# A change to a kernel

A Trainium2 kernel in raw Bass. Each change is traced through the code before it is run; then its result is given, and at the end why.

## The inputs

The reference program's inputs, by name, type and shape:

~~~text
x: float32 [12500, 128]
src: int32 [212500]
dst: int32 [212500]
edge_weight: float32 [212500]
L0_gnn_W1: float32 [128, 128]
L0_gnn_att_src1: float32 [4, 32]
L0_gnn_att_dst1: float32 [4, 32]
L0_gnn_bias1: float32 [128]
L0_gnn_W2: float32 [128, 128]
L0_gnn_att_src2: float32 [4, 32]
L0_gnn_att_dst2: float32 [4, 32]
L0_gnn_bias2: float32 [128]
L1_gnn_Wm: float32 [257, 128]
L1_gnn_bm: float32 [128]
L1_gnn_W1: float32 [256, 128]
L1_gnn_b1: float32 [128]
L1_gnn_W2: float32 [128, 128]
L1_gnn_b2: float32 [128]
~~~

## The kernel

This version passes the check below. Parts that the changes do not touch are left out, as marked.

~~~python
import itertools
from contextlib import ExitStack
import concourse.bass as bass
from concourse import mybir
F32 = mybir.dt.float32
I32 = mybir.dt.int32
ALU = mybir.AluOpType
ACT = mybir.ActivationFunctionType
AX_X = mybir.AxisListType.X
ENG = mybir.EngineType
P = 128
HID = 128
HEADS = 4
HD = HID // HEADS
N_NODES = 12500
N_EDGES = 212500
NT = -(-N_NODES // P)
N_PAD = NT * P
LAST_ROWS = N_NODES - (NT - 1) * P
CB = 32
NB = 52
# ... lines 22 to 24 left out
SC = 4
NS = CB // SC
RING = 5
HW = HD + 1
TW = HEADS * HW
RW = TW + 2 * HEADS
AW = TW + HEADS
QS = 4
UQ = 9
US = UQ * QS
UP = 2 * UQ
SPARE = 24
NQ = NB * UQ + SPARE
UNITS = -(-NQ // UQ)
LAST_Q = NQ - (UNITS - 1) * UQ
NJ = 2048
JB = NJ // P
XW = P + 2
XR = 8
KQ = 32
STEPS = 10
GT = 4
NG = -(-NT // GT)
NH = NT // 2
PARTS = [(0, 32), (32, 64), (64, NT)]
# ... lines 50 to 53 left out
assert KB * P == NCH and KB <= KQ and HEADS * CB == P and NH * 2 == NT
assert UNITS == NB + 3 and LAST_Q == 6 and NJ >= NQ * QS and NH == NB - 3
def due(value):
    return not isinstance(value, int) or value > 0
# ... lines 58 to 64 left out
        body(b, b % RING, b // RING)
def before(r, it):
    return (r - 1, it) if r else (RING - 1, it - 1)
def quads_of(u):
    return LAST_Q if isinstance(u, int) and u == UNITS - 1 else UQ
def tiles_of(g):
    return min(GT, NT - g * GT)
def window(j):
    starts = [c + QS * (c // CB) for c in range(NCH)]
    lo = sum(f + NT - 1 <= j * P for f in starts)
    return lo, max(sum(f <= j * P + P - 1 for f in starts), lo + 1)
FIRST_COLS = {"WT": HID, "att": 2 * HEADS, "Wx": RW}
REST_COLS = {"WT": HID, "att": 2 * HEADS, "Wx": RW, "Wz": HID, "WdT": HID, "U1z": HID, "U1a": HID, "U2": HID, "cols": 8, "bias2": HID, "b2": HID}
def columns(widths, name):
    at = sum(w for n, w in itertools.takewhile(lambda e: e[0] != name, widths.items()))
    return slice(at, at + widths[name])
def gnn_program(nc, x, xt, dst_rows, dst_ends, dst_last, d_idx, d_ew, first, rest, out):
    with ExitStack() as ctx:
        def sb(name, shape, dt=F32):
            return ctx.enter_context(nc.sbuf_tensor(name, shape, dt))
        def sem(name):
            return ctx.enter_context(nc.semaphore(name))
        def sems(name, n):
            return [sem(f"{name}{i}") for i in range(n)]
        def dram(name, shape, dt=F32):
            return nc.dram_tensor(name, shape, dt).ap()
        ctx.enter_context(nc.allow_non_contiguous_dma(reason="small index and weight layouts"))
        table = [dram(f"table{l}", [N_PAD, TW]) for l in range(2)]
        ztable = dram("ztable", [N_PAD, HID])
        zrow = dram("zrow", [N_PAD, HID])
        zt = dram("zt", [P, N_PAD])
        zh = dram("zh", [P, N_PAD])
        has_row = dram("has_row", [NT, P])
        d_neg = dram("d_neg", [NCH, P + 1])
        d_goes = dram("d_goes", [NB, 2, CB + 1])
        d_drel = dram("d_drel", [NJ, P])
        d_nd = dram("d_nd", [2, P, NJ])
        d_tbl = dram("d_tbl", [4, NJ], I32)
        G = sb("G", [P, RING, CB, RW])
        acc = sb("acc", [P, NT, AW])
        isend = sb("isend", [P, NCH])
        idx = sb("idx", [P, RING, CB], I32)
# ... lines 107 to 113 stand in the diff
        st = sb("st", [P, 3, QS, P])
        ch = sb("ch", [P, 8, P])
        m_end = sb("m_end", [P, CB + 1])
        s_end = sb("s_end", [P, CB + 1])
        ends_t = sb("ends_t", [P, 4, CB])
        kcol = sb("kcol", [P, 1])
        kx = sb("kx", [1, 2, HEADS])
        adst = sb("adst", [P, NT, 2 * HEADS])
        es = sb("es", [P, NT, HEADS])
        has = sb("has", [P, P])
        ident = sb("ident", [P, P])
        iota_row = sb("iota_row", [P, P])
        neg_p = sb("neg_p", [P, 1])
        one_col = sb("one_col", [P, 1])
        eps = sb("eps", [P, 1])
        zeros = sb("zeros", [1, 512])
        jval = sb("jval", [P, JB])
        c_first = sb("c_first", [P, sum(FIRST_COLS.values())])
        c_rest = sb("c_rest", [P, sum(REST_COLS.values())])
        WT, att, Wx = ([c_first[:, columns(FIRST_COLS, n)], c_rest[:, columns(REST_COLS, n)]] for n in ("WT", "att", "Wx"))
        Wz, WdT, U1z, U1a, U2s, wcols, bias2b, b2b = (c_rest[:, columns(REST_COLS, n)] for n in
                                                      ("Wz", "WdT", "U1z", "U1a", "U2", "cols", "bias2", "b2"))
        b1c, bias1c, wwc, bmc, bmu = (wcols[:, n:n + 1] for n in range(5))
        WdU = sb("WdU", [P, HID])
        accf = acc[:, :, :].rearrange("p t f -> p (t f)")
        Gf = G[:, :, :, :].rearrange("p a c f -> p (a c f)")
        adf = adst[:, :, :].rearrange("p t f -> p (t f)")
        Uc, Ec, Lc, LRc, Fc, RVc, MEc, XC = (ch[:, n, :] for n in range(8))
        ET, MT = Uc, Lc
        L_rows, R_rows, F_cols, R_cols = (ends_t[:, n, :] for n in range(4))
        ST = ch[:, :, :].rearrange("p (a n) f -> p a (n f)", a=2)
        node_buf = Gf[:, 2 * CB * RW:4 * CB * RW]
        def nb_part(at, n, w):
            return node_buf[:, at:at + n * GT * w].rearrange("p (n t f) -> p n t f", n=n, t=GT)
        xin = node_buf[:, 0:XR * GT * P].rearrange("p (n f) -> p n f", n=XR)
        own = nb_part(0, 3, TW)
        xg = nb_part(3 * GT * TW, 3, HID)
        O = nb_part(3 * GT * (TW + HID), 3, HID)
        XT = node_buf[:, 5120:6144].rearrange("p (n f) -> p n f", n=2)
        HT = nb_part(6144, 4, RW)
        zb_in = nb_part(0, 3, HID)
        OF = nb_part(3072, 4, HID)
# ... lines 156 to 176 left out
        ends_i = room(0, 2 * NCH).bitcast(I32).rearrange("p (a c) -> p a c", a=2)
        rows_i = room(2 * NCH, KB * XW).bitcast(I32).rearrange("p (k f) -> p k f", k=KB)
        last_i = room(5024, NCH).bitcast(I32)
# ... lines 180 to 188 left out
        tbl_i = accf[0:4 * JB, 2048:2048 + P].bitcast(I32)
        goes_s = accf[0:2 * KQ, 2304:2304 + P // CB * (CB + 1)].rearrange("p (n c) -> p n c", c=CB + 1)
        high = Gf[:, 4 * CB * RW:5 * CB * RW]
        got_i = high[:, 0:JB * XW].bitcast(I32).rearrange("p (j f) -> p j f", j=JB)
# ... lines 193 to 202 left out
        W_bank = bS + X_bank
        pads, consts, dve_step = sem("pads"), sem("consts"), sem("dve_step")
        in_last, in_rows, in_ends, in_first, in_rest = sem("in_last"), sem("in_rows"), sem("in_ends"), sem("in_first"), sem("in_rest")
        attw, attw_used = sem("attw"), sem("attw_used")
        neg_made, neg_out, goes_made, goes_out = sem("neg_made"), sem("neg_out"), sem("goes_made"), sem("goes_out")
        tp, tp_used = sem("tp"), sem("tp_used")
        cj_made, grow_in, drel_made, drel_out, nd_out = (sem("cj_made"), sem("grow_in"), sem("drel_made"), sem("drel_out"),
                                                         sems("nd_out", 3))
        tbl_out = sem("tbl_out")
        gathered, idx_in = sems("gathered", RING), sems("idx_in", RING)
        mask_in, sel_in, exp_in = sems("mask_in", RING), sems("sel_in", RING), sems("exp_in", RING)
        xr_in = sems("xr_in", 3)
        st_abs, st_made, ex_done = sem("st_abs"), sem("st_made"), sem("ex_done")
        a_read, mend_made, x_made = sem("a_read"), sem("mend_made"), sem("x_made")
        exps, v_made, chain = sem("exps"), sem("v_made"), sem("chain")
        s_abs, s_made, sel_done, acc_step = sem("s_abs"), sem("s_made"), sem("sel_done"), sem("acc_step")
        step_in, v_turned, v_added, scanned, s_turned, r_made = (sems("step_in", 4), sem("v_turned"), sem("v_added"), sem("scanned"),
                                                                 sem("s_turned"), sem("r_made"))
        zt_got, zh_ps, zh_step, zh_out = sem("zt_got"), sem("zh_ps"), sem("zh_step"), sem("zh_out")
        xin_in = sems("xin_in", XR)
        own_in, x_turned, xt_made, y_made, ht_made, pooled = sems("own_in", 3), sem("x_turned"), sem("xt_made"), sem("y_made"), sem("ht_made"), sem("pooled")
        stored = sems("stored", 4)
        wx_made, w_exp, al_made, own_made, o_made = sem("wx_made"), sem("w_exp"), sem("al_made"), sem("own_made"), sem("o_made")
        ln_in, ln_std, ln_made, zt_out, zb_out = sem("ln_in"), sem("ln_std"), sem("ln_made"), sems("zt_out", 2), sems("zb_out", 2)
        has_ps, has_made, has_out = sem("has_ps"), sem("has_made"), sem("has_out")
        f_turned, f_xt = sem("f_turned"), sem("f_xt")
        fin_in, f_zb, f_hps, f_h, f_relu, f_ops, f_o, f_std_in, f_std, f_norm, f_y = (
            sems("fin_in", 3), sem("f_zb"), sem("f_hps"), sem("f_h"), sem("f_relu"), sem("f_ops"), sem("f_o"),
            sem("f_std_in"), sem("f_std"), sem("f_norm"), sem("f_y"))
        out_stored = sems("out_stored", 4)
        def heads(v, w=HW):
            return v.rearrange("p (h f) -> p h f", h=HEADS)
        B_OF = [11, 11, 10, 10, 10]
        U_OF = [11] * RING
        block = ctx.enter_context(nc.Block())
        def landed(l, r, it):
            return it + 1 + l * B_OF[r]
        def unit_landed(l, r, it):
            return it + 1 + l * U_OF[r]
        def quad(l, u, i):
            return l * NQ + UQ * u + i
        def onehots(r, i):
# ... lines 245 to 250 stand in the diff
            return (0, 5 * NQ, 10 * NQ)[l]
        def acc_done(l, u, i, n):
            return acc_before(l) + (5 if l < 2 else 4) * (UQ * u + i) + n
        def groups_after(q):
            return () if q < 7 or q == 22 else (q - 7,) if q < 22 else (15,)
        def part_of(g):
            return 0 if g < 8 else 1 if g < 16 else 2
        def table_rows(t, g, w=None):
            rows = t[g * GT * P:(g * GT + tiles_of(g)) * P, :]
            return rows.rearrange("(t p) f -> p t f", p=P)
        def sync_program(sp):
            def x_load(g):
                if g >= XR:
                    sp.wait_ge(y_made, 2 * (g - XR + 1))
                sp.dma_start(xin[:, g % XR], xt[g]).then_inc(xin_in[g % XR], 16)
            def table_store(phase, to, g):
                n, w = tiles_of(g), TW if phase < 2 else HID
                if phase == 1:
                    sp.wait_ge(pooled, g + 1)
                else:
                    sp.wait_ge(ht_made, phase * NH + min(2 * g + 2, NH))
                sp.dma_start(table_rows(to, g), HT[:, g % 4, 0:n, 0:w]).then_inc(stored[g % 4], 16)
            def idx_load(l, b, r, it):
                done = 512 * (landed(l, r, it) - 1)
                if due(done):
                    sp.wait_ge(gathered[r], done)
                    sp.nop(nofuse=True)
                sp.dma_start(idx[:, r, :], d_idx[b]).then_inc(idx_in[r], 16)
            sp.dma_start(last_i, dst_last.rearrange("(a n) -> a n", a=1).to_broadcast([P, NCH])).then_inc(in_last, 16)
            for g in range(4):
                x_load(g)
            sp.dma_start(rows_i, dst_rows.rearrange("(k q) f -> q k f", q=P)).then_inc(in_rows, 16)
            for g in range(4, XR):
                x_load(g)
            for r in range(RING):
                idx_load(0, r, r, 0)
            for g in range(NG):
                if g + XR < NG:
                    x_load(g + XR)
                table_store(0, table[0], g)
                if g == 16:
                    sp.wait_ge(neg_made, 1)
                    sp.dma_start(d_neg.rearrange("(k q) f -> q k f", q=P), neg).then_inc(neg_out, 16)
            sp.wait_ge(drel_made, 1)
            sp.dma_start(d_drel.rearrange("(j p) f -> p j f", p=P), drel).then_inc(drel_out, 16)
            sp.wait_ge(tp_used, 1)
            goes_to = d_goes.rearrange("(k n) a c -> a k n c", n=P // CB)
            for a in range(2):
                sp.dma_start(goes_to[a], goes_s[a * KQ:a * KQ + KB]).then_inc(goes_out, 16)
            sp.wait_ge(tp_used, 2)
            sp.dma_start(d_tbl.rearrange("k (j f) -> (k j) f", f=P), tbl_i).then_inc(tbl_out, 16)
            def slot_stores():
                for n in range(8):
                    sp.wait_ge(tp_used, 2 + n + 1)
                    sp.dma_start(d_nd[n // 4, :, n % 4 * 512:n % 4 * 512 + 512], Sf[n % 3]).then_inc(nd_out[n % 3], 16)
                for n in range(3):
                    sp.wait_ge(nd_out[n], 48 if n < 2 else 32)
            def mask_load(l, b, r, it):
                free = l * NB + b - 1
                if due(free):
                    sp.wait_ge(mend_made, free)
                    sp.nop(nofuse=True)
                rows = d_neg[bass.ds(b * CB, CB), :]
                for h in range(HEADS):
                    sp.dma_start(nm[h * CB:(h + 1) * CB, r % 3, :], rows).then_inc(mask_in[r], 16)
                sp.dma_start(goes[:, r % 3].rearrange("p a c -> p (a c)"),
                             d_goes.rearrange("b a c -> b (a c)")[bass.ds(b, 1), :].to_broadcast([P, 2 * (CB + 1)])).then_inc(mask_in[r], 16)
            def sel_load(l, u, r, it):
                free = acc_done(l, u - RING, 8, 5 if l < 2 else 4) if not isinstance(u, int) or u >= RING else acc_before(l)
                if due(free):
                    sp.wait_ge(acc_step, free)
                    sp.nop(nofuse=True)
                n = quads_of(u) * QS
                sp.dma_start(regs_sel[:, r, :, 0:n], d_tbl[0:2, bass.ds(u * US, n)].rearrange("(a k) n -> a k n", a=1)).then_inc(sel_in[r], 16)
                sp.dma_start(nd[:, r, 0:n], d_nd[l // 2, :, bass.ds(u * US, n)]).then_inc(sel_in[r], 16)
            def exp_load(l, u, r, it):
                free = quad(l, u - 4, 0) if not isinstance(u, int) or u >= RING else quad(l, 0, 0)
                if due(free):
# ... lines 329 to 335 stand in the diff
                    if due(free):
                        sp.wait_ge(st_abs, free)
                        sp.nop(nofuse=True)
                    rows = d_drel.rearrange("(q s) f -> q (s f)", s=QS)[bass.ds(u * UQ + i, 1)]
                    sp.dma_start(xrf[i % 3], rows.to_broadcast([P, QS * P])).then_inc(xr_in[i % 3], 16)
            def gat_loads(l):
                if l == 0:
                    sp.wait_ge(drel_out, 16)
                    sp.wait_ge(tbl_out, 16)
                exp_load(l, 0, 0, 0)
                drel_load(l, 0, 0, 3)
                if l == 0:
                    sp.wait_ge(neg_out, 16)
                    sp.wait_ge(goes_out, 32)
                mask_load(l, 0, 0, 0)
                if l == 0:
                    slot_stores()
                exp_load(l, 1, 1, 0)
                drel_load(l, 0, 3, UQ)
                mask_load(l, 1, 1, 0)
                for u in range(2):
                    sel_load(l, u, u, 0)
                for u in range(1, 4):
                    drel_load(l, u, 0, 5)
                    exp_load(l, u + 1, u + 1, 0)
                    drel_load(l, u, 5, UQ)
                def body(b, r, it):
                    if not isinstance(b, int) or b + 4 < UNITS:
                        drel_load(l, b + 4, 0, 3)
                    if not isinstance(b, int) or b + RING < UNITS:
                        exp_load(l, b + RING, r, it + 1)
                    sel_load(l, b + 2, (r + 2) % RING, it + (r + 2) // RING)
                    if not isinstance(b, int) or b + 4 < UNITS:
                        drel_load(l, b + 4, 3, 5)
                    if not isinstance(b, int) or b + 2 < NB:
                        mask_load(l, b + 2, (r + 2) % RING, it + (r + 2) // RING)
                    if not isinstance(b, int) or b + 4 < UNITS:
                        drel_load(l, b + 4, 5, 7)
                    if not isinstance(b, int) or b + RING < NB:
                        idx_load(l, b + RING, r, it + 1)
                    if not isinstance(b, int) or b + 4 < UNITS:
                        drel_load(l, b + 4, 7, UQ)
# ... lines 378 to 380 left out
            def own_load(phase, g):
# ... lines 382 to 385 left out
                if phase == 2:
                    if g < NG - 1:
                        sp.dma_start(xg[:, g % 3], x[g * GT * P:(g + 1) * GT * P, :].rearrange("(t p) f -> p t f", p=P)).then_inc(own_in[g % 3], 32)
                    else:
                        full = (NT - 1) * P
# ... lines 391 to 397 left out
            def node_loads(phase):
# ... lines 399 to 411 left out
                if phase == 2:
                    sp.wait_ge(has_made, 1)
                    sp.dma_start(has_row, has_t[0:NT, :]).then_inc(has_out, 16)
# ... lines 415 to 419 left out
            def max_loads():
                l = 2
                def step_load(b, st_):
# ... lines 423 to 426 left out
                    sp.dma_start(ebuf[k], d_ew.rearrange("(s f) -> s f", f=SC * P)[bass.ds(n, 1)].to_broadcast([P, SC * P])).then_inc(step_in[k], 16)
                    rows = d_neg[bass.ds(n * SC, SC), 0:P].unsqueeze(0).to_broadcast([P, SC, P])
                    sp.dma_start(mbuf[k].rearrange("p (c f) -> p c f", c=SC), rows).then_inc(step_in[k], 16)
                def body(b, r, it):
                    for st_ in range(NS):
                        step_load(b, st_)
                        if st_ == 3:
                            sel_load(l, b + 1, (r + 1) % RING, it + (r + 1) // RING)
                            if not isinstance(b, int) or b + RING < NB:
                                idx_load(l, b + RING, r, it + 1)
                    if not isinstance(b, int) or 1 <= b <= NH:
# ... lines 438 to 440 left out
                        sp.dma_start(zt_in, zt[:, bass.ds((b - 1) * 2 * P, 2 * P)]).then_inc(zt_got, 16)
                        hr = has_row.rearrange("(h t) p -> h (t p)", t=2)[bass.ds(b - 1, 1)]
                        sp.dma_start(has_b, hr.to_broadcast([P, 2 * P])).then_inc(zt_got, 16)
                        if due(b - 1):
                            sp.dma_start(zh[:, bass.ds((b - 2) * 2 * P, 2 * P)], zh_o).then_inc(zh_out, 16)
# ... lines 446 to 451 left out
            def final_loads():
# ... lines 453 to 464 left out
                def store(g):
# ... lines 466 to 468 left out
                    else:
                        full = (NT - 1) * P
# ... lines 471 to 485 left out
        def pool_program(pool):
# ... lines 487 to 492 left out
            pool.iota(gs[:, 2, 0:NB], [[UQ, NB]], base=0, channel_multiplier=0, allow_small_or_imprecise_dtypes=True).then_inc(consts, 1)
# ... lines 494 to 497 left out
            def node_tables(g):
                n, w = tiles_of(g), g * GT
                rows = HT[:, g % 4, 0:n]
                pool.wait_ge(ht_made, NH + min(2 * g + 2, NH))
                cols = rows[:, :, 0:TW].rearrange("p t (h f) -> p t h f", h=HEADS)[:, :, :, 0:HD]
                add = bias2b.rearrange("p (h f) -> p h f", h=HEADS).unsqueeze(1).to_broadcast([P, n, HEADS, HD])
                pool.tensor_tensor(cols, cols, add, ALU.add)
                pool.tensor_copy(adst[:, w:w + n, :], rows[:, :, TW:RW]).then_inc(pooled, 1)
            def slot_rows():
                pool.wait_ge(cj_made, 1)
                for j in range(JB):
                    pool.indirect_dma_start(got_i[:, j, :], None, dst_rows,
                                            bass.IndirectOffsetOnAxis(ap=jsm[:, 1, j:j + 1].bitcast(I32), axis=0)).then_inc(grow_in, 16)
# ... lines 511 to 525 left out
            def final_rows(g):
                n = tiles_of(g)
                rows = zb_in[:, g % 3, 0:n]
                pool.wait_ge(fin_in[g % 3], 32 * (g // 3 + 1))
                pool.tensor_tensor(rows, rows, b2b.unsqueeze(1).to_broadcast([P, n, HID]), ALU.add).then_inc(f_zb, 1)
            def edge_gathers(l, from_table, width):
# ... lines 532 to 538 left out
                def body(b, r, it):
                    pool.wait_ge(idx_in[r], 16 * landed(l, r, it))
                    pool.nop(nofuse=True)
                    if l == 0 and isinstance(b, int) and b == RING - 1:
                        pool.wait_ge(drel_out, 16)
                        pool.wait_ge(tp, 10)
                    for m in range(4):
                        if not isinstance(b, int) or b >= RING:
# ... lines 547 to 550 left out
                        elif b >= 2 and UQ * (b - 2) + 2 * m > lag:
                            pool.wait_ge(sel_done, 2 * quad(l, b - 2, 2 * m - lag))
                        for c in range(8 * m, 8 * m + 8):
                            pool.indirect_dma_start(G[:, r, c, 0:width], None, from_table,
                                                    bass.IndirectOffsetOnAxis(ap=idx[:, r, c:c + 1], axis=0)).then_inc(gathered[r], 16)
# ... lines 556 to 569 left out
        def tensor_program(pe):
            def turn(to, frm, n=P):
                return pe.transpose(to, frm, ident[0:n, 0:n])
            def registers(v, top):
                _, values = nc.values_load_multi_w_load_instructions(
                    v, engines=[ENG.PE], min_val=0, max_val=top, bass_reorder=False,
                    skip_runtime_bounds_check_because="chunks, tiles and their products are clamped where the slots are made")
                return values
# ... lines 578 to 587 left out
            def multiply_group(phase, g):
                weights, w = ((Wx[0], RW), (Wx[1], RW), (Wz, HID))[phase]
                if phase == 0:
                    pe.wait_ge(xin_in[g % XR], 16 * (g // XR + 1))
                else:
                    pe.wait_ge(xt_made, (phase - 1) * NG + g + 1)
                rows = xin[:, g % XR] if phase == 0 else XT[:, g % 2]
                for half in range(tiles_of(g) // 2):
                    n = 2 * g + half
                    if due(phase * NH + n - 2):
                        pe.wait_ge(ht_made, phase * NH + n - 2)
                    for j in range(2):
                        mm = pe.matmul(Y_bank[n % 3][:, j * w:(j + 1) * w], rows[:, (2 * half + j) * P:(2 * half + j + 1) * P],
                                       weights, start=True, stop=True)
                    mm.then_inc(y_made, 1)
            def to_setup(n):
                if due(n - 2):
                    pe.wait_ge(tp_used, n - 2)
                return bS[n % 3]
            def setup_goes():
                pe.wait_ge(goes_made, 1)
                turn(to_setup(0)[0:2 * KQ, 0:P], goes_q.rearrange("p n k -> p (n k)")).then_inc(tp, 1)
            def setup_slots():
                pe.wait_ge(drel_made, 1)
                turn(to_setup(1)[0:4 * JB, 0:P], jsm[:, 9:13, :].rearrange("p k j -> p (k j)")).then_inc(tp, 1)
                for n in range(8):
                    to, frm = to_setup(2 + n), (drel, nd_rows)[n // 4]
                    for j in range(4):
                        tr = turn(to[:, j * P:(j + 1) * P], frm[:, n % 4 * 4 + j, :])
                    tr.then_inc(tp, 1)
            pe.wait_ge(in_first, 16)
            pe.matmul(bE[:, 0:2 * HEADS], WT[0], att[0], start=True, stop=True).then_inc(attw, 1)
            pe.wait_ge(attw_used, 1)
            for g in range(NG):
                multiply_group(0, g)
                if g == 3:
                    pe.wait_ge(in_rest, 16)
                    pe.matmul(bM[:, 0:2 * HEADS], WT[1], att[1], start=True, stop=True)
                    pe.matmul(bM[:, P:2 * P], WdT, U1a, start=True, stop=True)
                    pe.matmul(bM[:, 2 * P:2 * P + 1], U1a, bmc, start=True, stop=True).then_inc(attw, 1)
                    pe.wait_ge(consts, 8)
                    pe.wait_ge(pads, 1)
                if g == 18:
                    setup_goes()
# ... lines 632 to 647 stand in the diff
                    pe.wait_ge(sel_in[r], 32 * unit_landed(l, r, it))
                    pe.nop(nofuse=True)
                if k % 2 == 0:
                    if (not isinstance(u, int) or u < NB) and i < NS:
                        if l < 2:
                            pe.wait_ge(v_made, NS * (l * NB + u) + i + 1)
# ... lines 654 to 664 stand in the diff
                    if l < 2 and u == NB and k < 2:
                        free = acc_done(l, u, 0, 0)
                    if l == 2 and isinstance(u, int) and u == 0 and k < 3:
                        free = acc_before(l)
                if due(free):
                    pe.wait_ge(acc_step, free)
                w = RW if l < 2 else HID
                for j in range(2):
                    s = k % 2 * 2 + j
                    mm = pe.matmul(bank_of(l, u, r, k)[:, j * w:(j + 1) * w], S[:, onehots(r, i), s, :], Gf[:, bass.ds(chunk_at[0][s], w)], start=True, stop=True)
                mm.then_inc(sel_done, 1)
            def gat_edges(l):
                pe.wait_ge(ht_made, (l + 1) * NH)
                pe.matmul(bA[:, 0:512], zeros[0:1, 0:P], zeros[0:1, :], start=True, stop=True)
                pe.matmul(bA[:, 512:RING * P], zeros[0:1, 0:P], zeros[0:1, 0:RING * P - 512], start=True, stop=True)
                if l:
                    pe.wait_ge(pooled, NG)
                for u in range(4):
                    for i in range(UQ):
                        expand_quad(l, u, u, 0, i)
                def body(b, r, it):
                    some = not isinstance(b, int) or b > 0
                    more = not isinstance(b, int) or b + 4 < UNITS
                    pr, pit = before(r, it)
                    xr_, xit = (r + 4) % RING, it + (r + 4) // RING
                    x_quads = quads_of(b + 4) if more else 0
                    def old(first, last):
                        if some:
                            for k in range(first, last):
                                select_pair(l, b - 1, pr, pit, k)
                    def new(first, last):
                        for k in range(first, last):
                            select_pair(l, b, r, it, k)
                    def expand(first, last):
                        for i in range(first, min(last, x_quads)):
                            expand_quad(l, b + 4, xr_, xit, i)
                    old(8, 13)
                    pe.wait_ge(a_read, l * NB + b + 1)
                    pe.nop(nofuse=True)
                    expand(0, 1)
                    old(13, 15)
                    expand(1, 2)
# ... lines 707 to 710 left out
                    new(0, 2)
                    expand(6, 7)
                    new(2, 4)
                    expand(7, 8)
                    new(4, 6)
                    expand(8, 9)
                    new(6, 8)
# ... lines 718 to 720 left out
            def tail_quad(l, q):
                u, i = NB + q // UQ, q % UQ
# ... lines 723 to 747 left out
            def max_edges():
# ... lines 749 to 772 left out
                def body(b, r, it):
                    pr, pit = before(r, it)
                    some = not isinstance(b, int) or b > 0
# ... lines 776 to 786 left out
                    if not isinstance(b, int) or 1 <= b <= NH:
# ... lines 788 to 793 left out
            def final():
                def turn_acc(g):
                    n = tiles_of(g)
                    pe.wait_ge(acc_step, acc_done(2, NB, min(g, SPARE - 1), 4))
# ... lines 798 to 808 left out
                def rows(g):
# ... lines 810 to 816 left out
                def tail_pair(q, k):
                    if q < SPARE:
                        u, i = NB + q // UQ, q % UQ
                        select_pair(2, u, u % RING, u // RING, 2 * i + k)
                tail_quad(2, 0)
                for g in range(NG + 3):
                    if g >= 3:
                        rows(g - 3)
# ... lines 825 to 836 left out
        def scalar_program(act):
            act.dma_start(c_first[:, :], first).then_inc(in_first, 16)
            act.dma_start(c_rest[:, :], rest).then_inc(in_rest, 16)
            act.dma_start(ends_i, dst_ends).then_inc(in_ends, 16)
            def attention(l, frm):
                act.activation(Wx[l][:, TW:RW], frm[:, 0:2 * HEADS], ACT.Copy)
# ... lines 843 to 856 left out
            def products(phase, g):
                w = RW if phase < 2 else HID
                held = 16 * (phase * (NG // 4 + (1 if g % 4 == 0 else 0)) + g // 4)
                for half in range(tiles_of(g) // 2):
                    n = 2 * g + half
                    act.wait_ge(y_made, phase * NH + n + 1)
                    if due(held) and half == 0:
                        act.wait_ge(stored[g % 4], held)
                    if phase == 0:
                        act.activation(adst[:, 2 * n:2 * n + 2, :], Y_bank[n % 3][:, 0:2 * w].rearrange("p (t f) -> p t f", t=2)[:, :, TW:RW], ACT.Copy)
                    act.activation(HT[:, g % 4, 2 * half:2 * half + 2, 0:w],
                                   Y_bank[n % 3][:, 0:2 * w].rearrange("p (t f) -> p t f", t=2), ACT.Copy).then_inc(ht_made, 1)
            def distance(l, u, r, it, i):
                q = quad(l, u, i)
                act.wait_ge(xr_in[i % 3], 16 * (l * (NQ // 3) + UQ // 3 * u + i // 3 + 1))
# ... lines 872 to 877 left out
            def select_quad(l, u, r, it, i):
                q = quad(l, u, i)
                if i == 0:
                    act.wait_ge(sel_in[r], 32 * unit_landed(l, r, it))
# ... lines 882 to 884 left out
                for s in range(QS):
                    step = act.activation(S[:, onehots(r, i), s, :], iota_row[:, :], ACT.Abs, bias=nd[:, r, i * QS + s:i * QS + s + 1])
# ... lines 887 to 890 left out
            def gat_edges(l):
# ... lines 892 to 898 left out
                for u in range(4):
                    for i in range(UQ):
                        distance(l, u, u, 0, i)
                        hits(l, u, u, 0, i)
                def body(b, r, it):
                    some = not isinstance(b, int) or b > 0
                    more = not isinstance(b, int) or b + 4 < UNITS
                    pr, pit = before(r, it)
                    xr_, xit = (r + 4) % RING, it + (r + 4) // RING
                    x_quads = quads_of(b + 4) if more else 0
# ... lines 909 to 911 left out
                    def new(i):
                        select_quad(l, b, r, it, i)
                    def expand(first, last):
                        for i in range(first, min(last, x_quads)):
# ... lines 916 to 925 left out
                    new(0)
                    weights(b, r)
                    expand(3, 5)
                    new(1)
                    expand(5, 6)
                    new(2)
                    expand(6, 7)
                    new(3)
                    expand(7, 9)
                batches(act, body)
                for i in range(4, UQ):
                    select_quad(l, NB - 1, (NB - 1) % RING, (NB - 1) // RING, i)
            def tail_quad(l, q):
                u, i = NB + q // UQ, q % UQ
# ... lines 940 to 990 left out
            def max_edges():
                l = 2
                def rows(b, r, s):
# ... lines 994 to 996 left out
                def body(b, r, it):
                    pr, pit = before(r, it)
                    some = not isinstance(b, int) or b > 0
                    for s in range(NS):
# ... lines 1001 to 1006 left out
                        rows(b, r, s)
                batches(act, body)
                select_quad(l, NB - 1, (NB - 1) % RING, (NB - 1) // RING, UQ - 1)
            def final():
# ... lines 1011 to 1018 left out
                def normalize(g):
                    act.wait_ge(f_norm, g + 1)
                    for j in range(tiles_of(g)):
                        rows = OF[:, g % 4, j, :]
                        step = act.activation(rows, rows, ACT.Identity, bias=nmr[:, g % 2, j:j + 1], scale=rstd[:, g % 2, j:j + 1])
# ... lines 1024 to 1060 left out
        def vector_program(dve):
# ... lines 1062 to 1067 left out
            def registers(v, top):
                _, values = nc.values_load_multi_w_load_instructions(
                    v, engines=[ENG.DVE], min_val=0, max_val=top, bass_reorder=False,
                    skip_runtime_bounds_check_because="tiles are clamped where the slots are made")
                return values
# ... lines 1073 to 1088 left out
            crossed_i = gs[:, 0, 0:NB].bitcast(I32)
# ... lines 1090 to 1092 left out
            link(vec.tensor_scalar(crossed_i, gs[:, 5, 0:NB], float(CB + QS - 1), None, ALU.add))
# ... lines 1094 to 1096 left out
            link(vec.scalar_tensor_tensor(gs[:, 4, 0:NB], gs[:, 3, 0:NB], float(QS), firsts, ALU.mult, ALU.subtract))
# ... lines 1098 to 1103 left out
            vec.tensor_copy(jsm[:, 1, :].bitcast(I32), jsm[:, 0, :]).then_inc(cj_made, 1)
# ... lines 1105 to 1117 left out
            link(vec.tensor_tensor(jsm[:, 3, :], jval[:, :], jsm[:, 0, :], ALU.subtract))
            link(vec.tensor_tensor(jsm[:, 2, :], jsm[:, 3, :], jsm[:, 2, :], ALU.subtract))
            dve.wait_ge(in_ends, 16)
            link(vec.tensor_tensor(isend[:, :], ends_i[:, 0, :], ends_i[:, 1, :], ALU.not_equal))
            link(vec.memset(goes_s, -BIG))
            dve.wait_ge(tp, 1)
            vec.tensor_copy(goes_s[0:KQ, :, 1:CB + 1], bS[0][0:KQ, 0:P].rearrange("p (n c) -> p n c", c=CB))
            vec.tensor_copy(goes_s[KQ:2 * KQ, :, 0:CB], bS[0][KQ:2 * KQ, 0:P].rearrange("p (n c) -> p n c", c=CB)).then_inc(tp_used, 1)
            dve.wait_ge(grow_in, 16 * JB)
            tile_i = jsm[:, 14, :].bitcast(I32)
            link(vec.tensor_scalar(tile_i, got_i[:, :, P], 7, None, ALU.logical_shift_right))
            link(vec.tensor_copy(jsm[:, 15, :], tile_i))
            link(vec.tensor_tensor(jsm[:, 3, :], jsm[:, 2, :], jsm[:, 15, :], ALU.min))
            vec.tensor_tensor(jsm[:, 4, :], jsm[:, 2, :], jsm[:, 15, :], ALU.is_gt)
            vec.tensor_scalar(jsm[:, 10, :], jsm[:, 3, :], float(AW), None, ALU.mult)
            vec.tensor_scalar(jsm[:, 11, :], jsm[:, 3, :], float(2 * HEADS), None, ALU.mult)
            link(vec.tensor_scalar(jsm[:, 13, :], jsm[:, 3, :], float(P), None, ALU.mult))
            link(vec.scalar_tensor_tensor(jsm[:, 5, :], jsm[:, 4, :], 100000.0, jsm[:, 13, :], ALU.mult, ALU.add))
            ring_i = jsm[:, 6, :].bitcast(I32)
            link(vec.tensor_scalar(ring_i, jsm[:, 0, :], 1639.0, None, ALU.mult))
            link(vec.tensor_scalar(ring_i, ring_i, 18, None, ALU.logical_shift_right))
            link(vec.tensor_copy(jsm[:, 7, :], ring_i))
            link(vec.scalar_tensor_tensor(jsm[:, 8, :], jsm[:, 7, :], -float(RING * CB), jsm[:, 0, :], ALU.mult, ALU.add))
            vec.tensor_scalar(jsm[:, 9, :], jsm[:, 8, :], float(RW), None, ALU.mult)
            vec.tensor_scalar(jsm[:, 12, :], jsm[:, 8, :], float(HEADS), None, ALU.mult)
            vec.tensor_copy(drel, got_i[:, :, 1:P + 1])
            link(vec.tensor_tensor(nd_rows, got_i[:, :, 1:P + 1], got_i[:, :, 2:P + 2], ALU.is_equal))
            link(vec.tensor_tensor(drel, drel, jsm[:, 5, :].unsqueeze(2).to_broadcast([P, JB, P]), ALU.subtract))
            vec.scalar_tensor_tensor(nd_rows, nd_rows, -100000.0, drel, ALU.mult, ALU.add).then_inc(drel_made, 1)
            dve.wait_ge(tp, 2)
            vec.tensor_copy(tbl_i, bS[1][0:4 * JB, 0:P]).then_inc(tp_used, 1)
            for n in range(8):
                dve.wait_ge(tp, 2 + n + 1)
                if n >= 3:
                    dve.wait_ge(nd_out[n % 3], 16 * (n // 3))
                vec.tensor_scalar(Sf[n % 3], bS[(2 + n) % 3][:, :], -1.0, None, ALU.mult).then_inc(tp_used, 1)
            dve.wait_ge(neg_out, 16)
            dve.wait_ge(goes_out, 32)
            dve.wait_ge(drel_out, 16)
            dve.wait_ge(tbl_out, 16)
            vec.memset(G[:, 0:2, :, TW + HEADS:RW], 0.0)
            vec.memset(G[:, 4, :, TW + HEADS:RW], 0.0)
            def flat(t):
# ... lines 1161 to 1173 stand in the diff
                    ins.then_inc(acc_step, 1)
                def last_step():
                    value = acc_done(l, u, i, done[0])
                    if due(value):
                        dve.wait_ge(acc_step, value)
                for k in range(2):
                    bank = bank_of(l, u, r, 2 * i + k)
                    dve.wait_ge(sel_done, 2 * quad(l, u, i) + k + 1)
                    if l < 2 and k == 0:
                        rows = heads(accf[:, bass.ds(tiles[0], TW)])
                        factor = bank[:, TW + HEADS:RW].unsqueeze(2).to_broadcast([P, HEADS, HW])
                        last_step()
                        step(vec.scalar_tensor_tensor(rows, factor, 1.0, rows, ALU.add, ALU.mult))
                    for j in range(2):
                        cols = AW if l < 2 else HID
                        rows = accf[:, bass.ds(tiles[2 * k + j], cols)]
                        last_step()
                        step(vec.tensor_tensor(rows, rows, bank[:, j * w:j * w + cols], ALU.add))
                assert done[0] == ops
            def gat_edges(l):
                count = [0]
                def mark(ins):
                    count[0] += 1
                    ins.then_inc(chain, 1)
                def marked(b):
                    dve.wait_ge(chain, (l * NB + b) * STEPS + count[0])
                def step(ins, b):
                    mark(ins)
                    marked(b)
                def turn(to, frm):
                    for a in range(P // CB):
                        for c in range(P // CB):
                            last = vec.transpose(to[c * CB:(c + 1) * CB, a * CB:(a + 1) * CB], frm[a * CB:(a + 1) * CB, c * CB:(c + 1) * CB])
                    return last
                def logits(b, r, it):
                    done = quad(l, b + 4, 0) if not isinstance(b, int) or b + 4 < UNITS else (l + 1) * NQ
                    dve.wait_ge(gathered[r], 512 * landed(l, r, it))
                    dve.wait_ge(ex_done, done)
                    rows = G[:, r, :, 0:TW].rearrange("p c (h f) -> p h c f", h=HEADS)[:, :, :, HD]
                    step(vec.tensor_tensor(Uc.rearrange("p (h c) -> p h c", h=HEADS), rows,
                                           bA[:, r * P:(r + 1) * P].rearrange("p (c h) -> p h c", h=HEADS), ALU.add), b)
                    vec.memset(bA[:, r * P:(r + 1) * P], 0.0).then_inc(a_read, 1)
# ... lines 1216 to 1242 left out
                def exponents(b, r):
                    marked(b)
                    vec.tensor_tensor(XC, Ec, MT, ALU.subtract).then_inc(x_made, 1)
                    vec.tensor_tensor(G[:, r, :, TW:TW + HEADS], MT.rearrange("p (h c) -> p c h", h=HEADS),
                                      isend[:, bass.ds(b * CB, CB)].unsqueeze(2).to_broadcast([P, CB, HEADS]), ALU.mult)
                def scales(b, r):
                    dve.wait_ge(exps, l * NB + b + 1)
                    step(vec.tensor_scalar(G[0:1, r, 0, TW + HEADS:RW], kx[:, 1, :], -1.0, None, ALU.add), b)
                def values(b, r, s):
                    rows = G[:, r, s * SC:(s + 1) * SC, 0:TW].rearrange("p c (h f) -> p c h f", h=HEADS)[:, :, :, 0:HD]
                    weights = bP[:, 0:P].rearrange("p (h c) -> p c h", h=HEADS)[:, s * SC:(s + 1) * SC, :]
                    vec.tensor_tensor(rows, rows, weights.unsqueeze(3).to_broadcast([P, SC, HEADS, HD]), ALU.mult).then_inc(v_made, 1)
# ... lines 1255 to 1260 left out
                vec.memset(G[:, 2:4, :, TW + HEADS:RW], 0.0)
# ... lines 1262 to 1264 left out
                def body(b, r, it):
                    some = not isinstance(b, int) or b > 0
# ... lines 1267 to 1289 left out
                for i in range(4, UQ):
                    select_quad(l, NB - 1, (NB - 1) % RING, (NB - 1) // RING, i)
            def tail_quad(l, q):
                u, i = NB + q // UQ, q % UQ
                select_quad(l, u, u % RING, u // RING, i)
            def part_logits(phase, part):
# ... lines 1296 to 1300 left out
                dve.wait_ge(acc_step, acc_done(phase - 1, NB, (6, 14, SPARE - 1)[part], 5))
# ... lines 1302 to 1304 left out
                link(vec.tensor_tensor(m, m, cells[:, :, TW:AW], ALU.add))
# ... lines 1306 to 1337 left out
            def norm_rows(g):
# ... lines 1339 to 1341 left out
                rows = O[:, g % 3, 0:n]
# ... lines 1343 to 1345 left out
                link(vec.tensor_tensor(rows.rearrange("p t (h f) -> p t h f", h=HEADS), feats(acc[:, a:a + n, 0:TW]),
                                       feats(own[:, g % 3, 0:n]), ALU.add))
                link(vec.scalar_tensor_tensor(rows, rows, 0.0, xg[:, g % 3, 0:n], ALU.max, ALU.add))
                for j in range(n):
                    ins = vec.bn_stats(stats[:, g % 2, j, :], rows[:, j, :])
# ... lines 1351 to 1392 left out
            def max_edges():
# ... lines 1394 to 1419 left out
                def body(b, r, it):
                    pr, pit = before(r, it)
                    some = not isinstance(b, int) or b > 0
# ... lines 1423 to 1429 left out
                    if not isinstance(b, int) or 1 <= b <= NH:
                        half_hidden(b)
                batches(dve, body)
                for i in range(6, UQ):
                    select_quad(l, NB - 1, (NB - 1) % RING, (NB - 1) // RING, i)
            def final():
# ... lines 1436 to 1442 left out
                def rows(g):
# ... lines 1444 to 1464 left out
                for g in range(NG + 4):
# ... lines 1466 to 1469 left out
                    if 3 <= g <= NG + 2:
                        rows(g - 3)
# ... lines 1472 to 1494 left out
def layouts(x, src, dst, edge_weight, W_1, att_src_1, att_dst_1, bias_1, W_2, att_src_2, att_dst_2, bias_2, Wm, bm, U1, b1, U2, b2):
# ... lines 1496 to 1506 left out
    def spread(w):
        a = np.zeros((HID, RW), np.float32)
# ... lines 1509 to 1517 left out
    return {
# ... lines 1519 to 1525 left out
        "first": np.concatenate([W_1.T, blocks(att_src_1, att_dst_1), spread(W_1)], axis=1),
# ... lines 1527 to 1543 left out
~~~

## The check

Each version is built for the chip and then run in the instruction-level simulator with its race detector on. The run must end, and the outputs must be finite and agree with the reference within bounds. A version can fail by a data race, a semaphore race, a deadlock, NaN or inf, wrong values, a read of memory that it has not written, or a refusal by the build. The simulator fills memory that was never written with NaN and refuses most reads of bytes that still belong to an earlier tile.

## Change 1, to the kernel above

~~~diff
--- before.py
+++ after.py
@@ -107,7 +107,7 @@
         nm = sb("nm", [P, 3, P + 1])
         goes = sb("goes", [P, 3, 2, CB + 1])
         regs_sel = sb("regs_sel", [1, RING, 2, US], I32)
-        regs_exp = sb("regs_exp", [1, RING, 2, US], I32)
+        regs_exp = sb("regs_exp", [1, RING, UQ, 2, QS], I32)
         nd = sb("nd", [P, RING, US])
         S = sb("S", [P, RING, QS, P])
         xr = sb("xr", [P, 3, QS, P])
@@ -245,6 +245,9 @@
             return (UQ * r + i) % RING
         def in_layer(l, u):
             return l < 2 and (not isinstance(u, int) or u < NB)
+        def quads_loaded(l, u, i):
+            new = 4 if l < 2 else 6
+            return (0, new) if i < new else (new, quads_of(u))
         def bank_of(l, u, r, k):
             return W_bank[(UP * r + k) % 5] if in_layer(l, u) else bS[k % 3]
         def acc_before(l):
@@ -329,7 +332,9 @@
                     sp.wait_ge(ex_done, free)
                     sp.nop(nofuse=True)
                 n = quads_of(u) * QS
-                sp.dma_start(regs_exp[:, r, :, 0:n], d_tbl[2:4, bass.ds(u * US, n)].rearrange("(a k) n -> a k n", a=1)).then_inc(exp_in[r], 16)
+                rows = d_tbl[2:4, bass.ds(u * US, n)].rearrange("k (q s) -> k q s", s=QS)
+                for k in range(2):
+                    sp.dma_start(regs_exp[:, r, 0:quads_of(u), k], rows[k:k + 1]).then_inc(exp_in[r], 16)
             def drel_load(l, u, first, last):
                 for i in range(first, min(last, quads_of(u))):
                     free = quad(l, u, i) - 2
@@ -632,16 +637,17 @@
             setup_slots()
             def expand_quad(l, u, r, it, i):
                 if i == 0:
-                    pe.wait_ge(exp_in[r], 16 * unit_landed(l, r, it))
+                    pe.wait_ge(exp_in[r], 32 * unit_landed(l, r, it))
                     pe.nop(nofuse=True)
-                tiles = registers(regs_exp[0:1, r, 0, i * QS:(i + 1) * QS], (NT - 1) * 2 * HEADS)
-                chunks = registers(regs_exp[0:1, r, 1, i * QS:(i + 1) * QS], (RING * CB - 1) * HEADS)
+                slots = registers(regs_exp[0:1, r, i].rearrange("a k s -> a (k s)"), max((NT - 1) * 2, RING * CB - 1) * HEADS)
+                tiles, chunks = slots[0:QS], slots[QS:2 * QS]
                 pe.wait_ge(st_made, quad(l, u, i) + 1)
                 for s in range(QS):
                     mm = pe.matmul(bA[:, bass.ds(chunks[s], HEADS)], st[:, i % 3, s, :], adf[:, bass.ds(tiles[s], HEADS)],
                                    start=False, stop=True, skip_group_check=True)
                 mm.then_inc(ex_done, 1)
             chunk_at = [None]
+            held = [None]
             def select_pair(l, u, r, it, k):
                 i, ops = k // 2, 5 if l < 2 else 4
                 if k == 0:
@@ -654,11 +660,14 @@
                         else:
                             pe.wait_ge(r_made, NS * u + i + 1)
                         pe.nop(nofuse=True)
-                    chunk_at[0] = registers(regs_sel[0:1, r, 0, i * QS:(i + 1) * QS], (RING * CB - 1) * RW)
+                    first, last = quads_loaded(l, u, i)
+                    if i == first:
+                        held[0] = registers(regs_sel[0:1, r, 0, first * QS:last * QS], (RING * CB - 1) * RW)
+                    chunk_at[0] = held[0][(i - first) * QS:(i - first + 1) * QS]
                     pe.wait_ge(s_made, quad(l, u, i) + 1)
                 if in_layer(l, u):
-                    free = acc_done(l, u, i - 2, 0 if k % 2 == 0 else ops - 2)
-                    if isinstance(u, int) and u == 0 and k < 5:
+                    free = acc_done(l, u, i - 2, ops - 2) if k % 2 == 0 else 0
+                    if isinstance(u, int) and u == 0 and k < 3:
                         free = acc_before(l)
                 else:
                     free = acc_done(l, u, i - 1, 0 if k % 2 == 0 else ops - 2)
@@ -1161,13 +1170,17 @@
                 return t.rearrange("p h c -> p (h c)")
             def back(t):
                 return t[:, ::-1]
+            held = [None]
             def select_quad(l, u, r, it, i):
                 ops = 5 if l < 2 else 4
                 w = RW if l < 2 else HID
                 if i == 0:
                     dve.wait_ge(sel_in[r], 32 * unit_landed(l, r, it))
                     dve.nop(nofuse=True)
-                tiles = registers(regs_sel[0:1, r, 1, i * QS:(i + 1) * QS], (NT - 1) * AW)
+                first, last = quads_loaded(l, u, i)
+                if i == first:
+                    held[0] = registers(regs_sel[0:1, r, 1, first * QS:last * QS], (NT - 1) * AW)
+                tiles = held[0][(i - first) * QS:(i - first + 1) * QS]
                 done = [0]
                 def step(ins):
                     done[0] += 1
~~~

### Trace

**Step 1. Hunks in order.**
- `regs_exp` goes from `[1, RING, 2, US]` to `[1, RING, UQ, 2, QS]`.
- `quads_loaded` is new. It gives (0, 4) or (4, end) for `l < 2`, and (0, 6) or (6, end) for layer 2.
- `exp_load` issues two DMAs per unit, each adding 16 to `exp_in[r]`.
- `expand_quad` waits for 32 per lap and loads eight registers at once, with one common top.
- `select_pair` keeps a batch of chunk registers in `held`. In-layer pairs change their `acc_step` wait, which guards the five `W_bank` banks.
- The vector `select_quad` keeps a batch of tile registers in its own `held`.

**Step 2. Is the new `regs_exp` filled completely and in the right order?** US is 36, so both shapes hold 5*72 words and space does not change. For u = 0, n = 36. `rows` is [2, 9, 4] and `rows[k:k+1]` is [1, 9, 4]. The destination `regs_exp[:, r, 0:9, k]` is also [1, 9, 4], with a step of 8 words between quads. Row 2 of `d_tbl` goes to k = 0 and row 3 to k = 1, as before. For u = 54, `quads_of` gives 6 and n = 24, so the view is [1, 6, 4]. The reader takes `regs_exp[0:1, r, i]` as [1, 2, 4] and flattens it to 8 contiguous words: tiles at 0..3, chunks at 4..7. `expand(first, last)` stops at `x_quads` = 6, so unwritten quads of the last unit are not read. Splitting a dimension after a dynamic slice also occurs in `heads(accf[:, bass.ds(tiles[0], TW)])`. The layout is right.

**Step 3. Can a wait on `exp_in` be met by the wrong increments?** Per lap the slot gets 32. Lap 0 waits for 32, lap 1 for 64, and layer 1 lap 0 for 32*12 = 384 after eleven laps. UNITS = 55, so every slot does have 11 laps. The next lap's DMA waits `ex_done` >= `quad(l, u - 4, 0)`, the end of unit u - 5. The tensor engine can only get there after its own wait on the full 32. Increments of two laps therefore never mix. The two DMAs of one lap write disjoint words, and the wait takes their full sum, as the Trainium skill's DMA page requires when it says only the full count shows that data has landed. The same `ex_done` wait orders the refill after the register loads. For layer 1's first five units the wait is `quad(1, 0, 0)` = 492, all of layer 0.

**Step 4. Is the common top harmful?** The top is max(194, 159)*4 = 776, equal to the former tile top 97*8. For `adf`, 776 + 4 = 780 <= 784. For `bA` the former top was 636, and 640 columns are zeroed. The real chunk values are unchanged, so actual accesses stay in 0..639. A static range check in the builder would need `bA` to have at least 780 columns. The declaration of `bA` is left out. The 640 columns zeroed here need two banks, 1024 columns if declared whole. This stays open, with nothing printed against it.

**Step 5. Bank waits, by number.** Pair p = 18u + k uses bank p % 5, since 18*5 is a multiple of 5. The previous user of the bank is p - 5. A quad has five steps: the scale, two adds for the first pair (ending at 3), two for the second (ending at 5).
- Even k = 2i: p - 5 is the odd pair of quad i - 3, freed at `acc_done(i-2, 0)`. The new wait is `acc_done(i-2, 3)`, which is stronger.
- Odd k = 2i + 1: p - 5 is the even pair of quad i - 2, freed at `acc_done(i-2, 3)`. The odd pair now has no wait, but the even pair just before it on the same engine has waited for exactly that value.

First unit: k = 0, 1, 2 take `acc_before`. k = 3 has free = 0 and uses bank 3 for the first time in the layer, behind k = 2's wait. k = 4 waits `acc_before + 3`, and k = 5 reuses bank 0, whose reads ended at step 3. Middle, k = 10 (i = 5): wait for quad 3 step 3. Bank of pair 5 (quad 2) is free, and k = 11 reuses pair 6 (quad 3, even), free. Crossing units, k = 0: i - 2 = -2 is quad 7 of u - 1, again step 3. k = 1 reuses pair 14 of u - 1, the even pair of quad 7. Exact. No bank conflict arises.

**Step 6. Does the earlier wait close a cycle?** The even pair of quad i needs quad i - 2 up to its first pair. The vector engine needs only `sel_done` for pair 2(i - 2), issued four pairs before. Direct dependence is fine. The interleaving matters at `old(8, 13)`, then `a_read`, then `old(13, 15)`. k = 12 now waits for quad 4 step 3 before the `a_read` wait and `expand(0, 1)`; formerly k = 13 waited so after them. The vector engine's `logits(b)` needs `ex_done` = `quad(l, b + 4, 0)`, all expanded in the previous tensor body, so `logits` before or after quad 4 does not stall on k = 12. A cycle would need a vector wait on `expand` of b + 4, or on a scalar product behind it, ahead of quad 4. The vector body, lines 1267 to 1289, is left out. In `new(0, 2)`, `new(2, 4)` and so on, the even and odd pairs are adjacent, so nothing moves across another wait.

**Step 7. Tail banks.** From unit NB on `in_layer` is false and the old branch remains: k < 2 waits for all in-layer quads, k = 2 waits for `acc_done(NB, 0, 0)`, k = 3 for step 3. The hunk does not touch this.

**Step 8. Are the held registers those of the right quads?** For `l < 2` the tensor body does `old` from k = 8 (i = 4) of b - 1, then `new` for k = 0..7 (i = 0..3) of b. At i = 4 the batch 4..8 is loaded, 20 values. At i = 0 the batch 0..3 is loaded, 16 values. Every body begins its two groups with a load, so nothing held passes a loop edge. `held[0][(i - 4)*4 : ...]` for i = 8 is 16..19, in range. The vector epilogue `range(4, UQ)` begins at 4, and for layer 2 `range(6, UQ)` begins at 6, matching `new = 6`. Layer 2's tensor body is left out; the split by six can only be seen on the vector side. In the tail, unit 54 gives (0, 4), (4, 6) for `l < 2` and (0, 6) for layer 2. With i = 5 as its last, this is covered, and `sel_load` wrote n = 24 entries.

**Step 9. Is a batch read before it lands, or after its slot is refilled?** The first batch follows `sel_in` and `nop(nofuse=True)`; the second comes later on the same sequencer. The refill waits `acc_done(l, u - RING, 8, ops)`, the last step of the last quad. Vector loads precede it in program order, and tensor loads precede the `sel_done` that this step waited for. Values in registers do not depend on the slot afterwards. Each engine has its own `held`, and the expansion registers are separate objects.

**Step 10. Register space.** The tensor engine holds up to 24 selection values in layer 2, and 20 plus 8 expansion values in layers 0 and 1. The Trainium skill does not say how many registers a sequencer has. No printed line shows a limit being exceeded, or a limit on values per load.

**Step 11. Weighing.** The riskiest new access is the odd pair's matmul into its `W_bank` without its own wait. `free = acc_done(l, u, i - 2, ops - 2) if k % 2 == 0 else 0` closes it, since the even pair waits for exactly the odd pair's bank. Remaining doubts are register supply or the widened top at build, and the hidden vector order for a deadlock. The forecast is that the version will pass.

Verdict before the run: it passes the check (chance of passing: 80 in 100).

### Result

The version passed the check.

## Why change 1 passed

A near version failed with a data race:

~~~text
PsumBankConflict: PSUM bank conflict (core 0): PE WRITE(bS0) and the earlier DVE READ(bS0) both use PSUM bank 5, partitions 0-31, and nothing orders them: the earlier instruction is DVE instruction #164 and engine PE is only synchronized with DVE instructions through #160.
Prior Instruction I-60538 : DVE TensorTensor out=[dt.float32@acc_set:R[DVE_tmp_60541][[13328, 128], [1, 136]]] in=[dt.float32@acc_set:R[DVE_tmp_60541][[13328, 128], [1, 136]], dt.float32@bS0_set+140:[[512, 128], [1, 136]]] op=AluOpType.add  update:S[acc_step]++1
[cut]
~~~

From that version to this one:

~~~diff
--- before.py
+++ after.py
@@ -668,5 +668,5 @@
                 if in_layer(l, u):
                     free = acc_done(l, u, i - 2, ops - 2) if k % 2 == 0 else 0
-                    if isinstance(u, int) and u == 0 and k < 5:
+                    if isinstance(u, int) and u == 0 and k < 3:
                         free = acc_before(l)
                 else:
~~~

The tight spot is the reuse of the five `W_bank` banks, now that odd pairs have no wait. Bank `(UP * r + k) % 5` was last used five pairs earlier. The even pair waits for `acc_done(l, u, i - 2, ops - 2)`, step 3 of quad i - 2. That frees its own bank and also the bank of the odd pair that follows it on the tensor engine.

The first unit is the exception. With `k < 3`, pair 4 still waits for `acc_before(l) + 3`, and pair 5 reuses bank 0 behind it. With the near version's `k < 5`, pair 4 waited only for `acc_before(l)`, and pair 5 has no wait.

The message fits. The unordered DVE read is an add from `bS0_set+140`, 136 columns wide. RW is 140 and AW is 136, so it is the j = 1 add of the first pair of a quad or of its second pair, into `acc`. Pair 5 writing bank 0 over quad 0's step 3 is the likely pair; the message prints neither the unit nor k. The rule comes from the message (one bank, same partitions, no order). The Trainium skill's PSUM page says the same clash raises `PSUM_COLLISION` on a chip. A chip was not run.

The trace in hindsight. The forecast was right. Step 5 decided it: it lists k = 0, 1, 2 under `acc_before`, gives pair 4 the wait for `acc_before + 3`, and puts pair 5 on bank 0 behind it. The near version takes that wait from pair 4 and so leaves pair 5 uncovered.

The pass settles three open doubts for the build and simulator: the widened top of 776 on `bA` (step 4), the earlier wait of pair 12 ahead of `a_read` (step 6), and the register supply (step 10). Steps 4, 6 and 8 rested partly on left-out lines: the declaration of `bA`, the vector body, and layer 2's tensor body. Behaviour on a chip is not run.

To carry over. When a wait is dropped because the instruction before it on the same engine waits for enough, recount the special case for the first trips: each pair that reuses a bank needs a preceding wait that covers that bank's last read.
